# A change to a kernel

A Trainium2 kernel in raw Bass. Each change is traced through the code before it is run; then its result is given, and at the end why.

## The inputs

From the reference program:

~~~python
kernel_name = 'mk_cond_resid_d2_seqx_r4_aac9f7'
~~~

The reference program's inputs, by name, type and shape:

~~~text
x: float32 [8, 512, 256]
cond_256: float32 [8, 64]
L0_cond_Wqkv: float32 [768, 256]
L0_cond_bqkv: float32 [768]
L0_cond_Wout: float32 [256, 256]
L0_cond_bout: float32 [256]
L0_cond_Wc1: float32 [256, 320]
L0_cond_bc1: float32 [256]
L0_cond_Wc2: float32 [16, 256]
L0_cond_bc2: float32 [16]
L0_cond_We1: float32 [256, 64]
L0_cond_be1: float32 [256]
L0_cond_We2: float32 [256, 256]
L0_cond_be2: float32 [256]
L0_cond_ln_g: float32 [256]
L0_cond_ln_b: float32 [256]
L1_cond_rms_w: float32 [256]
L1_cond_wg_W: float32 [256, 8]
L1_cond_wg_b: float32 [8]
L1_cond_gg_W: float32 [64, 8]
L1_cond_gg_b: float32 [8]
L1_cond_W1: float32 [8, 256, 512]
L1_cond_b1: float32 [8, 512]
L1_cond_W2: float32 [8, 512, 512]
L1_cond_b2: float32 [8, 512]
L1_cond_W3: float32 [8, 512, 256]
L1_cond_b3: float32 [8, 256]
~~~

## The kernel

This version passes the check below. Parts that the changes do not touch are left out, as marked.

~~~python
from contextlib import ExitStack
import numpy as np
import concourse.bass as bass
from concourse import mybir
P = 128
B, S, E = 8, 512, 256
H, HD = 16, 16
CD = 64
NX, M = 8, 512
T = B * S
ET = E // P
TT = S // P
G = 4
# ... lines 14 to 17 left out
Q_PARTS = (0, 0, 1)
K_PARTS = (0, 1, 0)
STACK = HD * len(Q_PARTS)
ROW_HALF = P // 2
SHIFT_UNIT = 32768.0
PSCALE = 8.0
# ... lines 24 to 29 left out
CAP = T + TS
ROW = E + 16
VW = E + HD
CW, DEST = E, E + NX
PADS = (S + TS) // P
WEIGHTS = (ET + M // P) * M + M // P * E
LAYERS = {"w1": (0, M), "w2": (ET * M, M), "w3": ((ET + M // P) * M, E)}
HALF = WEIGHTS // 2
QUARTER = WEIGHTS // 4
WSCALE = 16.0
# ... lines 40 to 42 left out
I32 = mybir.dt.int32
ALU = mybir.AluOpType
ACT = mybir.ActivationFunctionType
X = mybir.AxisListType.X
# ... lines 47 to 63 left out
def program(nc, dram, out):
    with ExitStack() as ctx:
        def sb(name, shape, dt=F32):
            return ctx.enter_context(nc.sbuf_tensor(name, shape, dt))
# ... lines 68 to 75 left out
        parts_dram = nc.dram_tensor("parts_dram", [2, 2 * E, S], F16).ap()
# ... lines 77 to 83 left out
def after(engine, semaphore, count):
    if not (isinstance(count, int) and count == 0):
        engine.wait_ge(semaphore, count)
SHIFTS_AT = {14: (0, 1), 2: (1, 0), 6: (2, 0), 10: (3, 0)}
PLAN = {
    0: [("coh", 0, 0)],
    1: [("ot", 3, -1), ("v", 0, 1)],
    2: [("at", 1, -1), ("v", 1, 1)],
    3: [("v", 2, 1), ("op", 0, -1)],
# ... lines 93 to 113 stand in the diff
        return []
    i, ahead = SHIFTS_AT[s % SLOTS]
    b = s // SLOTS + ahead
    return [("mt", i, b)] if 0 <= b < B else []
def tasks(s):
    early = [(what, 0, 0) for what in SETUP_PLAN.get(s, [])]
    here = [(what, i, s // SLOTS + ahead) for what, i, ahead in PLAN[s % SLOTS]]
    return early + [t for t in here if 0 <= t[2] < B]
# ... lines 122 to 131 left out
def attention(nc, dram, banks, w, start, region, expert, first_row, raw, raw_in, xs, parts_dram, out):
    with ExitStack() as own:
        def sb(name, shape, dt=F32):
            return own.enter_context(nc.sbuf_tensor(name, shape, dt))
        def sem(name):
            return own.enter_context(nc.semaphore(name))
        wox, bvx = sb("wox", [P, ET, E + NX]), sb("bvx", [P, VW])
        w = dict(w, wo=wox[:, :, 0:E], bv=bvx[:, 0:E])
        w.update({n: sb("w_" + n, INPUTS[n]) for n in FIRST_LOADS + SECOND_LOADS + THIRD_LOADS if n not in w})
        high = {n: sb(n + "_hi", [P, ET, VW if n == "wv" else E], F16) for n in SPLIT}
# ... lines 142 to 148 stand in the diff
        fp, sq, fpT = sb("fp", [B, E]), sb("sq", [B, E]), sb("fpT", [P, ET, B])
        lg, st = sb("lg", [B, S]), sb("st", [B, 8])
        fa = sb("fa", [P, TT, B])
        ident = sb("ident16", [P, P], F16)
        ones, ones16, tri16 = sb("ones", [P, P]), sb("ones16", [P, P], F16), sb("tri16", [P, P], F16)
# ... lines 154 to 161 left out
        shift = sb("shift", [G, 2, S], F16)
# ... lines 163 to 165 left out
        z, ez = sb("z", [P, TT, H]), sb("ez", [P, TT, H])
        coh = sb("coh", [P, 2, TT, H])
        div, rdiv = sb("div", [P, TT, G]), sb("rdiv", [P, TT, G])
# ... lines 169 to 188 stand in the diff
        used, number = sb("used", [P, NO]), sb("number", [P, NO])
        owned = sb("owned", [P, NO, NX])
        x_in, xr_in = sem("x_in"), sem("xr_in")
        first_in, second_in, third_in, bias_in = sem("first_in"), sem("second_in"), sem("third_in"), sem("bias_in")
        w_high, w_low, wg_set, wgr_set, boc_set = sem("w_high"), sem("w_low"), sem("wg_set"), sem("wgr_set"), sem("boc_set")
        cleared, ones_set, bank_cleared, fields_set = sem("cleared"), sem("ones_set"), sem("bank_cleared"), sem("fields_set")
        max_set, field_exp, field_set = sem("max_set"), sem("field_exp"), sem("field_set")
        fp_set = sem("fp_set")
        x_hi, x_lo = sem("x_hi"), sem("x_lo")
        parts_high, parts_done = sem("parts_high"), sem("parts_done")
        parts_out, stack_in = sem("parts_out"), sem("stack_in")
        a_ready, a_read, b_ready, b_read = sem("a_ready"), sem("a_read"), sem("b_ready"), sem("b_read")
        mx_split, shift_in = sem("mx_split"), sem("shift_in")
        slots_free, out_copied = sem("slots_free"), sem("out_copied")
# ... lines 203 to 210 stand in the diff
        block = own.enter_context(nc.Block())
        def evicted(engine, t):
            side, no = USES[t]
            engine.wait_ge(misc_read[side], no + 1)
        @block.sync
        def _(sp):
            def load(names, done):
                for n in names:
                    sp.dma_start(w[n][tuple(slice(None) for _ in w[n].shape)], dram[n]).then_inc(done, 16)
            def load_x(b):
                sp.dma_start(xT[:, :, :], dram["xT"][:, :, b * S:(b + 1) * S]).then_inc(x_in, 16)
            def write_parts(b):
                sp.wait_ge(parts_done, 4 * b + 4)
# ... lines 224 to 239 stand in the diff
                    .then_inc(rows_kept, 16)
            def fill(end):
                sp.dma_start(xs[bass.ds(end, S + TS), :].rearrange("(p r) n -> p r n", r=PADS), pads[:, :, :])\
                    .then_inc(filled, 16)
            load_x(0)
            load(FIRST_LOADS, first_in)
            load(THIRD_LOADS, third_in)
# ... lines 247 to 254 stand in the diff
                        load_x(b + 3)
                    if 0 <= b - 1:
                        keep_rows(b - 1)
                    if 0 <= b < B:
                        sp.dma_start(xr[:, :, 0:E], dram["x"][:, b * TT:(b + 1) * TT, :]).then_inc(xr_in, 16)
                if at == 15 and 0 <= b + 2 < B:
                    write_parts(b + 2)
                if s == -1:
                    sp.wait_ge(fields_set, 1)
                    sp.dma_start(xs[NX * CAP:NX * CAP + TS, :].rearrange("(p r) n -> p r n", r=TS // P),
                                 pads[:, 0:TS // P, :]).then_inc(filled, 16)
                if s == 6 * SLOTS + 8:
                    for half in range(2):
                        sp.dma_start(raw[:, half, :], dram["we"][:, 0, half * HALF:(half + 1) * HALF]).then_inc(raw_in[half], 16)
                    for n in ("b1", "b2"):
                        sp.dma_start(w[n][:, :, :], dram[n]).then_inc(bias_in, 16)
                if s == (B - 1) * SLOTS + 12:
                    sp.wait_ge(ends_set, 1)
# ... lines 273 to 280 left out
        def _(pool):
# ... lines 282 to 292 left out
            def fade(i, b):
                evicted(pool, ("ot", 2 * i + 1, b))
                c = slice(i * E // 2, (i + 1) * E // 2)
                pool.wait_ge(fv_set, b + 1)
                nc.gpsimd.tensor_tensor(att[:, :, c], att[:, :, c], fv[:, :, c], ALU.add).then_inc(faded, 1)
            def field_values(b):
                evicted(pool, ("vs", 0, b))
                evicted(pool, ("fa", 0, 0))
# ... lines 301 to 315 stand in the diff
                    for t in range(TT):
                        pool.indirect_dma_start(out=xs, out_offset=bass.IndirectOffsetOnAxis(ap=slot[:, i, t:t + 1], axis=0),
                                                in_=rows[:, t, :], in_offset=None).then_inc(scattered, 16)
            nc.gpsimd.memset(ones[:, :], 1.0).then_inc(cleared, 1)
            nc.gpsimd.memset(v[:, :, :, 0:H, SUM:SUM + 1], 1.0).then_inc(cleared, 1)
# ... lines 321 to 326 stand in the diff
            nc.gpsimd.memset(pads[:, :, :], 0.0).then_inc(cleared, 1)
# ... lines 328 to 334 stand in the diff
            for s in range(FIRST, LAST):
                b, at = s // SLOTS, s % SLOTS
                if at == 1 and 0 <= b < B:
                    evicted(pool, ("coh", 0, b))
                    nc.gpsimd.tensor_scalar(z[:, :, :], z[:, :, :], -88.0, None, ALU.max).then_inc(z_ready, 1)
                if at == 2:
                    if 0 <= b - 1 < B:
                        fade(1, b - 1)
                    if 0 <= b < B:
# ... lines 344 to 361 stand in the diff
        def _(pe):
            def a_tile(s, n):
                h = s // TT % NG * G + head_of(n, True)
                at, par, no = s % TT, s // SLOTS % 2, s * G + n
                if no >= A_RING:
                    pe.wait_ge(a_read, no - A_RING + 1)
                if s % SLOTS == 0 and n == 0:
                    pe.wait_ge(stack_in, READS * (s // SLOTS + 1))
# ... lines 370 to 372 left out
            def b_tile(s, n):
                h = s // TT % NG * G + n
                at, par, no = s % TT, s // SLOTS % 2, s * G + n
                if no >= B_RING:
                    pe.wait_ge(b_read, no - B_RING + 1)
                if at == 0 and n == 0:
                    pe.wait_ge(shift_in, 32 * (s // TT + 1))
                r = slice(h % 2 * ROW_HALF, h % 2 * ROW_HALF + STACK + 1)
                nc.tensor.matmul(b_bank[no % B_RING][:, :], k[r, par, h // 2, at * P:(at + 1) * P], q[r, par, h // 2, :],
                                 start=True, stop=True).then_inc(b_ready, 1)
            def pv(s):
                g, jt, par = s // TT % NG, s % TT, s // SLOTS % 2
                pe.wait_ge(b_read, (s + 1) * G)
# ... lines 386 to 395 stand in the diff
                last.then_inc(slots_free, 1)
            def inputs_ready(t):
                what, i, b = t
                if what in ("pj", "c1", "v"):
# ... lines 400 to 406 stand in the diff
                elif what == "cond":
                    pe.wait_ge(second_in, 16 * len(SECOND_LOADS))
                elif what in ("wog", "gg"):
                    pe.wait_ge(boc_set, 2)
                    pe.wait_ge(wgr_set, 1)
                elif what == "fp":
                    evicted(pe, ("cond", 0, 0))
                elif what == "fpT":
                    pe.wait_ge(fp_set, 1)
                elif what == "field":
                    evicted(pe, ("fpT", 0, 0))
                    pe.wait_ge(third_in, 16 * len(THIRD_LOADS))
                elif what == "fa":
                    pe.wait_ge(field_set, 1)
                elif what == "coh":
                    evicted(pe, ("c1", 0, b))
# ... lines 423 to 433 stand in the diff
                    pe.wait_ge(faded, 2 * b + i + 1)
                elif what == "op":
                    evicted(pe, ("at", 0, b))
                    evicted(pe, ("at", 1, b))
                    evicted(pe, ("wog", 0, 0))
# ... lines 439 to 445 stand in the diff
                    done = nc.tensor.matmul(out_ap, a, c, start=(first and n == 0), stop=(last and n == 2),
                                            skip_group_check=True)
                return done
            def turned(m, src):
                for t in range(TT):
                    last = nc.tensor.transpose(m[:, t * P:(t + 1) * P], src(t), w["ident"][:, :])
                return last
            def product(t):
# ... lines 454 to 458 left out
                if what in ("pj", "c1"):
                    n = "wc1x" if what == "c1" else "wq" if i < ET else "wk"
                    f = slice(i % ET * P, (i % ET + 1) * P)
                    for e in range(ET):
                        last = thirds(m[:, :], high[n][:, e, f], low[n][:, e, f], x_high[:, b % 2, e, :], x_low[:, b % 2, e, :],
                                      e == 0, e == ET - 1, False)
                elif what == "v":
                    r = slice(i * P, (i + 1) * P)
                    for e in range(ET):
                        last = thirds(m[:, 0:VW], high["wv"][:, e, :], low["wv"][:, e, :], x_high[:, b % 2, e, r],
                                      x_low[:, b % 2, e, r], e == 0, e == ET - 1, True)
                elif what == "cond":
                    for f in range(ET):
                        nc.tensor.matmul(m[:, f * B:(f + 1) * B], w["we1"][:, f * P:(f + 1) * P], w["cT"][:, :],
                                         start=(f == 0), stop=True, skip_group_check=True)
                        last = nc.tensor.matmul(m[:, (ET + f) * B:(ET + f + 1) * B], w["wc1c"][:, f * P:(f + 1) * P],
                                                w["cT"][:, :], start=False, stop=True, skip_group_check=True)
                elif what == "wog":
# ... lines 477 to 480 left out
                    for e in range(ET):
                        last = nc.tensor.matmul(m[:, ET * NX:(ET + 1) * NX], bocr[:, e, :], wgr[:, e, :],
                                                start=False, stop=(e == ET - 1), skip_group_check=True)
                elif what == "gg":
                    for c in range(B):
                        last = nc.tensor.matmul(m[:, c * NX:(c + 1) * NX], crep[:, c, :], w["gg"][:, :],
                                                start=(c == 0), stop=True, skip_group_check=True)
                elif what == "fp":
                    for e in range(ET):
                        last = nc.tensor.matmul(m[0:B, 0:E], e1[:, e, :], w["we2"][:, e, :], start=(e == 0), stop=(e == ET - 1))
                elif what == "fpT":
                    for e in range(ET):
                        last = nc.tensor.transpose(m[:, e * B:(e + 1) * B], fp[:, e * P:(e + 1) * P], w["ident"][0:B, 0:B])
                elif what == "field":
                    for e in range(ET):
                        last = nc.tensor.matmul(m[0:B, :], fpT[:, e, :], w["pe"][:, e, :], start=(e == 0), stop=(e == ET - 1))
                elif what == "fa":
                    for t2 in range(TT):
                        last = nc.tensor.transpose(m[:, t2 * B:(t2 + 1) * B], lg[:, t2 * P:(t2 + 1) * P], w["ident"][0:B, 0:B])
                elif what == "coh":
                    for t2 in range(TT):
                        for e in range(ET):
                            last = nc.tensor.matmul(m[:, t2 * H:(t2 + 1) * H], hT[:, e, t2 * P:(t2 + 1) * P],
# ... lines 504 to 512 stand in the diff
                        last = nc.tensor.transpose(turned_shift[:, t2 * P:(t2 + 1) * P], mxp[:, i % 2, t2, :], ident[:, :])
                elif what == "ot":
                    last = turned(m, lambda t2: oT[:, t2 * P:(t2 + 1) * P])
                elif what == "at":
                    last = turned(m, lambda t2: att[:, t2, i * P:(i + 1) * P])
                elif what == "op":
                    for e in range(ET):
                        last = nc.tensor.matmul(m[:, 0:E + NX], attT[:, e, i * P:(i + 1) * P], wox[:, e, :],
                                                start=(e == 0), stop=(e == ET - 1))
                elif what == "count":
                    marks = both[:, :, :].rearrange("p t e -> p (t e)")
                    nc.tensor.matmul(m[:, 0:TT * NX], tri16[:, :], marks, start=True, stop=True, skip_group_check=True)
                    for t2 in range(1, TT + 1):
                        last = nc.tensor.matmul(m[:, t2 * NX:(TT + 1) * NX], ones16[:, :], marks[:, 0:(TT + 1 - t2) * NX],
                                                start=False, stop=(t2 == TT), skip_group_check=True)
                last.then_inc(misc_ready[side], 1)
# ... lines 529 to 544 left out
        def _(act):
            def ready(t):
                side, no = USES[t]
                act.wait_ge(misc_ready[side], no + 1)
                return misc[side], misc_read[side]
            def split_weights(n):
                act.wait_ge(*((first_in, 16 * len(FIRST_LOADS)) if n in FIRST_LOADS else (third_in, 16 * len(THIRD_LOADS))))
                nc.scalar.activation(high[n][:, :, 0:E], w[n][:, :, :], ACT.Copy, scale=PSCALE).then_inc(w_high, 1)
            def split_x(b):
# ... lines 554 to 557 left out
                nc.scalar.activation(x_high[:, b % 2, :, :], xT[:, :, :], ACT.Copy).then_inc(x_hi, 1)
            def take(t):
                what, i, b = t
                if what == "pj":
                    m, done = ready(t)
                    after(act, parts_done, 4 * b)
                    nc.scalar.activation(full[:, i, :], m[:, :], ACT.Identity, scale=1.0 / PSCALE,
                                         bias=w["bq" if i < ET else "bk"][:, i % ET:i % ET + 1]).then_inc(done, 1)
                elif what == "c1":
# ... lines 567 to 572 stand in the diff
                elif what == "cond":
                    m, done = ready(t)
                    for f in range(ET):
                        nc.scalar.activation(e1[:, f, :], m[:, f * B:(f + 1) * B], ACT.Relu, bias=w["be1"][:, f:f + 1])
                    for f in range(ET):
                        last = nc.scalar.activation(cbias[:, f, :], m[:, (ET + f) * B:(ET + f + 1) * B], ACT.Identity,
                                                    bias=w["bc1"][:, f:f + 1])
                    last.then_inc(done, 1)
                elif what == "field":
                    m, done = ready(t)
                    act.wait_ge(max_set, 1)
                    nc.scalar.activation(lg[:, :], m[0:B, :], ACT.Exp, bias=st[:, 5:6], accum_out=st[:, 6:7]).then_inc(done, 1)
            def copy_out(s):
                act.wait_ge(slots_free, s + 1)
                if s // TT > 0:
                    step = s // TT - 1
# ... lines 589 to 600 stand in the diff
                    if n == 0:
                        after(act, slots_free, max(s - TT + 1, 0))
                    act.wait_ge(b_ready, no + 1)
                    nc.scalar.activation(pr[:, s % TT, n, :], b_bank[no % B_RING][:, :], ACT.Exp, scale=SCALE).then_inc(b_read, 1)
            for n in SECOND_LOADS:
                act.dma_start(w[n][tuple(slice(None) for _ in w[n].shape)], dram[n]).then_inc(second_in, 16)
# ... lines 607 to 609 left out
            for s in range(FIRST, LAST):
                b, at = s // SLOTS, s % SLOTS
# ... lines 612 to 616 left out
                if at % TT == 0 and scored(s - 1):
                    copy_out(s - 1)
                if 4 <= at < 8 and 0 <= b - 1 < B:
# ... lines 620 to 632 stand in the diff
                    act.wait_ge(z_ready, b + 1)
                    nc.scalar.activation(ez[:, :, :], z[:, :, :], ACT.Exp, scale=-1.0).then_inc(ez_ready, 1)
                if at == 4 and 0 < b + 2 < B:
                    split_x(b + 2)
        @block.vector
        def _(dve):
            V = nc.vector
            n_link = [0]
            def chain(ins):
                n_link[0] += 1
                ins.then_inc(link, 1)
                dve.wait_ge(link, n_link[0])
            def reduce_head(s, n):
# ... lines 646 to 648 left out
                V.tensor_reduce(mx[:, g % 2, s % TT, c:c + 1], a_bank[no % A_RING][:, :], X, ALU.max).then_inc(a_read, 1)
            def split_maxima(g):
                dve.wait_ge(a_read, (g + 1) * TT * G)
                V.tensor_scalar(mxp[:, g % 2, :, :], mx[:, g % 2, :, :], -1.0 / SHIFT_UNIT, None, ALU.mult).then_inc(mx_split, 1)
            def newton(r, t, m):
                chain(V.tensor_tensor(t, r, r, ALU.mult))
                chain(V.scalar_tensor_tensor(t, t, -0.5, m, ALU.mult, ALU.mult))
                chain(V.scalar_tensor_tensor(r, t, 1.5, r, ALU.add, ALU.mult))
            def first_guess(r, t, m):
                chain(V.tensor_scalar(t.bitcast(I32), m.bitcast(I32), 1, None, ALU.arith_shift_right))
                chain(V.tensor_scalar(r.bitcast(I32), t.bitcast(I32), -1.0, float(0x5f3759df), ALU.mult, ALU.add))
            def take(t):
# ... lines 661 to 676 stand in the diff
                                          w["gate_b"][:, 0:1, :].to_broadcast([P, B, NX]), ALU.add))
                    V.tensor_tensor(gb, gb, w["gate_b"][:, 1:2, :].to_broadcast([P, B, NX]), ALU.add).then_inc(done, 1)
                    dve.wait_ge(done, no + 1)
                elif what == "fp":
                    chain(V.tensor_tensor(fp[:, :], m[0:B, 0:E], w["be2"][:, :], ALU.add))
                    chain(V.reduce_sum(st[:, 0:1], fp[:, :], axis=X))
                    V.tensor_scalar(st[:, 1:2], st[:, 0:1], 1.0 / E, None, ALU.mult).then_inc(done, 1)
                    dve.wait_ge(done, no + 1)
# ... lines 685 to 692 left out
                    V.tensor_tensor(fp[:, :], fp[:, :], w["ln_b"][:, :], ALU.add).then_inc(fp_set, 1)
# ... lines 694 to 713 left out
                elif what == "op":
# ... lines 715 to 717 left out
                    V.tensor_tensor(rows[:, i, 0:E + NX], m[:, 0:E + NX], xr[:, i, :], ALU.add).then_inc(done, 1)
                elif what == "count":
                    chain(V.tensor_tensor(row[:, :, :], start[:, None, :].to_broadcast([P, TT, NX]),
                                          m[:, 0:TT * NX].rearrange("p (t e) -> p t e", t=TT), ALU.add))
                    V.tensor_tensor(start[:, :], start[:, :], m[:, TT * NX:(TT + 1) * NX], ALU.add).then_inc(done, 1)
                    dve.wait_ge(done, no + 1)
                    if b == B - 2:
                        V.tensor_copy(iend[:, :], start[:, :]).then_inc(ends_set, 1)
                elif what == "ot":
                    dve.wait_ge(coh_set, b + 1)
                    o = m[:, :].rearrange("p (t h r) -> p t h r", t=TT, h=G)
                    chain(V.tensor_tensor(div[:, :, :], o[:, :, :, SUM], coh[:, b % 2, :, i * G:(i + 1) * G], ALU.mult))
                    chain(V.reciprocal(rdiv[:, :, :], div[:, :, :]))
                    V.tensor_tensor(att[:, :, i * G * HD:(i + 1) * G * HD].rearrange("p t (h d) -> p t h d", h=G),
                                    o[:, :, :, 0:HD], rdiv[:, :, :, None].to_broadcast([P, TT, G, HD]), ALU.mult)\
                        .then_inc(done, 1)
            def over_experts(a):
# ... lines 735 to 779 stand in the diff
                chain(V.tensor_scalar(icount[:, :], counted[:, :], float(TS - 1), None, ALU.add))
                chain(V.tensor_scalar(icount[:, :], icount[:, :], TS.bit_length() - 1, None, ALU.arith_shift_right))
                chain(V.tensor_copy(tiles[:, :], icount[:, :]))
                chain(V.tensor_scalar(tiles[:, :], tiles[:, :], 1.0, None, ALU.max))
                chain(V.tensor_copy(ends[:, :], tiles[:, :]))
                for e in range(1, NX):
                    chain(V.tensor_tensor(ends[:, e:e + 1], ends[:, e:e + 1], ends[:, e - 1:e], ALU.add))
# ... lines 787 to 793 left out
                chain(V.tensor_tensor(owned[:, :, :], w["count"][:, None, 0:NX].to_broadcast([P, NO, NX]),
                                      number[:, :, None].to_broadcast([P, NO, NX]), ALU.is_equal))
                chain(V.tensor_tensor(owned[:, :, :], owned[:, :, :], moved[:, None, :].to_broadcast([P, NO, NX]), ALU.mult))
                chain(V.reduce_sum(number[:, :], owned[:, :, :], axis=X))
                chain(V.tensor_scalar(used[:, :], w["count"][:, :], ends[:, NX - 1:NX], None, ALU.is_lt))
                chain(V.scalar_tensor_tensor(number[:, :], w["count"][:, :], float(TS), number[:, :], ALU.mult, ALU.subtract))
# ... lines 800 to 812 left out
            V.tensor_copy(crep[:, :, :], w["cT"][:, :, None].to_broadcast([CD, B, P])).then_inc(boc_set, 1)
            V.tensor_copy(bocr[:, :, :], w["boc"][:, :, None].to_broadcast([P, ET, P])).then_inc(boc_set, 1)
            for f in range(ET):
                chain(V.tensor_scalar(wgr[:, f, :], w["wg"][:, f, :], w["rms_w"][:, f:f + 1], None, ALU.mult))
            V.memset(sq[:, 0:1], 0.0).then_inc(wgr_set, 1)
            V.tensor_scalar(high["wv"][:, :, E:E + NX], wgr[:, :, :], PSCALE, None, ALU.mult).then_inc(wg_set, 1)
            dve.wait_ge(wg_set, 1)
# ... lines 820 to 826 stand in the diff
                b, at = s // SLOTS, s % SLOTS
                if s == -18:
                    split_weights("wc1x")
                    split_weights("wv")
                for t in shift_task(s):
                    split_maxima(t[2] * NG + t[1])
                if scored(s + LEAD):
                    reduce_head(s + LEAD, 0)
# ... lines 835 to 848 stand in the diff
    MT = M // P
    SUB = TS // P
    with ExitStack() as own:
        def sb(name, shape, dt=F32):
            return own.enter_context(nc.sbuf_tensor(name, shape, dt))
        def sem(name):
            return own.enter_context(nc.semaphore(name))
# ... lines 856 to 861 left out
        x_in, turned, x_hi, x_lo = sem("xt_in"), sem("xt_turned"), sem("x_hi"), sem("x_lo")
        made = [sem(f"layer{i}") for i in range(3)]
        full = [sem(f"full{i}") for i in range(2)]
        hi = [sem(f"hi{i}") for i in range(2)]
# ... lines 866 to 889 left out
        def _(sp):
            def load(i):
                row = sp.value_load(first_row[0:1, bass.ds(i, 1)], min_val=0, max_val=NX * CAP)
                sp.dma_start(x[:, :, :], xs[bass.ds(row, TS), 0:E].rearrange("(s p) e -> p s e", p=P)).then_inc(x_in, 16)
            def load_tag(i, par):
                row = sp.value_load(first_row[0:1, bass.ds(i, 1)], min_val=0, max_val=NX * CAP)
# ... lines 896 to 1096 left out
def kernel(**inputs):
# ... lines 1098 to 1102 left out
    for n, shape in INPUTS.items():
        assert list(arrays[n].shape) == shape, n
        dram[n] = nc.dram_tensor("in_" + n, shape, F32, kind="ExternalInput").ap()
# ... lines 1106 to 1121 left out
    dest = np.arange(T, dtype=np.float32).reshape(-1, P).T
# ... lines 1123 to 1152 left out
~~~

## The check

Each version is built for the chip and then run in the instruction-level simulator with its race detector on. The run must end, and the outputs must be finite and agree with the reference within bounds. A version can fail by a data race, a semaphore race, a deadlock, NaN or inf, wrong values, a read of memory that it has not written, or a refusal by the build. The simulator fills memory that was never written with NaN and refuses most reads of bytes that still belong to an earlier tile.

## Change 1, to the kernel above

~~~diff
--- before.py
+++ after.py
@@ -93,21 +93,21 @@
     4: [("op", 1, -1)],
     5: [("ot", 0, 0), ("op", 2, -1)],
     6: [("op", 3, -1)],
-    7: [("vs", 0, 0)],
+    7: [("vs", 0, 0), ("c1", 0, 1)],
     8: [("pj", 0, 2)],
     9: [("ot", 1, 0), ("v", 3, 1)],
     10: [("pj", 1, 2)],
-    11: [("at", 0, 0), ("count", 0, -1)],
-    12: [("pj", 2, 2)],
-    13: [("ot", 2, 0), ("c1", 0, 1)],
-    14: [("pj", 3, 2)],
+    11: [("at", 0, 0)],
+    12: [("pj", 2, 2), ("count", 0, -1)],
+    13: [("ot", 2, 0), ("pj", 3, 2)],
+    14: [],
     15: [("c1", 1, 1)],
 }
 SETUP_PLAN = {-17: ["cond", "wog"], -16: ["gg", "fp"], -12: ["fpT"], -11: ["field"], -9: ["fa"]}
-ROUTE_AT = {7: [0], 8: [1, 2], 9: [3], 10: [4], 11: [5]}
+ROUTE_AT = {(9, 0): 0, (10, 1): 1, (11, 0): 2, (11, 1): 3, (12, 0): 4, (13, 1): 5}
 SLOTS = NG * TT
 LEAD = 6
-FIRST, LAST = -28, B * SLOTS + 13
+FIRST, LAST = -28, B * SLOTS + 15
 READS = 16 * 2 * 2 * len(Q_PARTS)
 def shift_task(s):
     if s % SLOTS not in SHIFTS_AT:
@@ -142,7 +142,8 @@
         low = {n: sb(n + "_lo", [P, ET, VW if n == "wv" else E], F16) for n in SPLIT}
         wgr = sb("wgr", [P, ET, NX])
         bocr = sb("bocr", [P, ET, P])
-        crep = sb("crep", [CD, B, P])
+        early = sb("early", [P, B * P])
+        crep = early[0:CD, :].rearrange("c (b p) -> c b p", p=P)
         gbias = sb("gbias", [P, B, NX])
         cbias = sb("cbias", [P, ET, B])
         e1 = sb("e1", [P, ET, B])
@@ -169,20 +170,23 @@
         att = sb("att", [P, TT, E])
         attT = sb("attT", [P, ET, S])
         vsum, fv = sb("vsum", [P, E]), sb("fv", [P, TT, E])
+        vhalf = early[:, 0:2 * E].rearrange("p (t h d) -> p t h d", t=2, d=HD)
+        vpart = early[:, 2 * E:3 * E]
         xr = sb("xr", [P, TT, E + NX])
         rows = sb("rows", [P, TT, ROW])
         pads = sb("pads", [P, PADS, ROW])
         dest = sb("dest_rows", [P, T // P], I32)
-        slot = sb("slot", [P, 2, TT], I32)
+        slot, place = sb("slot", [P, 2, TT], I32), sb("place", [P, 2, TT])
         iend = sb("iend", [P, NX], I32)
         squared = sb("squared", [P, TT, E], BF16)
-        ssq, ms, rstd, t4 = (sb(n, [P, TT]) for n in ("ssq", "ms", "rstd", "t4"))
+        ssq, ms, rstd, power = (sb(n, [P, TT]) for n in ("ssq", "ms", "rstd", "power"))
+        best_logit, total, inverse, first_key, second_key = (
+            sb(n, [P, TT]) for n in ("best_logit", "total", "inverse", "first_key", "second_key"))
         top = sb("top", [P, 2, TT])
         hot = sb("hot", [P, 2, TT, NX])
-        logit, gate, left, key, row = (sb(n, [P, TT, NX]) for n in ("logit", "gate", "left", "key", "row"))
+        logit, gate, left, key, row, part = (sb(n, [P, TT, NX]) for n in ("logit", "gate", "left", "key", "row", "part"))
         both = sb("both", [P, TT, NX], F16)
         picked = sb("picked", [P, 2, TT, NX])
-        place = sb("place", [P, 2, TT])
         NO = TILES_MAX + 2
         icount = sb("icount", [P, NX], I32)
         counted, tiles, ends, moved = (sb(n, [P, NX]) for n in ("counted", "tiles", "ends", "moved"))
@@ -203,8 +207,11 @@
         misc_ready, misc_read = [sem("ready0"), sem("ready1")], [sem("read0"), sem("read1")]
         z_ready, ez_ready, coh_set = sem("z_ready"), sem("ez_ready"), sem("coh_set")
         fv_set, faded, xr_ready = sem("fv_set"), sem("faded"), sem("xr_ready")
-        squares, logits_set, gate_exp = sem("squares"), sem("logits_set"), sem("gate_exp")
+        squares, logit_link, logits_set, gate_exp = sem("squares"), sem("logit_link"), sem("logits_set"), sem("gate_exp")
+        best_set, hot_set, row_link, picked_set = sem("best_set"), sem("hot_set"), sem("row_link"), sem("picked_set")
+        v_set, vhalf_set, vpart_set = sem("v_set"), sem("vhalf_set"), sem("vpart_set")
         marked, placed, scattered = sem("marked"), sem("placed"), sem("scattered")
+        slot_set = sem("slot_set")
         rows_kept, ends_set, filled = sem("rows_kept"), sem("ends_set"), sem("filled")
         link = sem("link")
         a_bank, b_bank, pv_bank, misc = banks[0:3], banks[3:5], banks[5], banks[6:8]
@@ -224,16 +231,21 @@
                 for c in range(2):
                     sp.dma_start(parts_dram[c].rearrange("(i p) n -> p i n", p=P), parts[:, c, :, :])\
                         .then_inc(parts_out, 16)
-            def read_stacks(b):
+            def read_stacks(b, j):
                 sp.wait_ge(parts_out, 32 * (b + 1))
                 if b >= 2:
                     sp.wait_ge(b_ready, (b - 1) * SLOTS * G)
                 for half in range(2):
-                    for j in range(len(Q_PARTS)):
-                        r = slice(half * ROW_HALF + j * HD, half * ROW_HALF + (j + 1) * HD)
-                        for stack, c, first in ((q, Q_PARTS[j], 0), (k, K_PARTS[j], E)):
-                            here = parts_dram[c][first:first + E, :].rearrange("(i two d) n -> two d i n", two=2, d=HD)
-                            sp.dma_start(stack[r, b % 2, :, :], here[half]).then_inc(stack_in, 16)
+                    r = slice(half * ROW_HALF + j * HD, half * ROW_HALF + (j + 1) * HD)
+                    for stack, c, first in ((q, Q_PARTS[j], 0), (k, K_PARTS[j], E)):
+                        here = parts_dram[c][first:first + E, :].rearrange("(i two d) n -> two d i n", two=2, d=HD)
+                        sp.dma_start(stack[r, b % 2, :, :], here[half]).then_inc(stack_in, 16)
+            def store_shift(g, b):
+                evicted(sp, ("mt", g, b))
+                for half in range(2):
+                    r = half * ROW_HALF + STACK
+                    sp.dma_start(q[r:r + 1, b % 2, 2 * g:2 * g + 2, :], shift[2 * half:2 * half + 2, g % 2, :])\
+                        .then_inc(shift_in, 16)
             def keep_rows(b):
                 evicted(sp, ("op", 3, b))
                 sp.dma_start(out[b * S:(b + 1) * S, :].rearrange("(t p) e -> p t e", p=P), rows[:, :, 0:E])\
@@ -247,8 +259,10 @@
             sp.wait_ge(ones_set, 2)
             for s in range(FIRST, LAST):
                 b, at = s // SLOTS, s % SLOTS
-                if at == 1 and 0 <= b + 1 < B:
-                    read_stacks(b + 1)
+                for t in shift_task(s):
+                    store_shift(t[1], t[2])
+                if 1 <= at < 4 and 0 <= b + 1 < B:
+                    read_stacks(b + 1, at - 1)
                 if at == 7:
                     if 1 <= b + 3 < B:
                         sp.wait_ge(x_lo, b + 3)
@@ -301,15 +315,61 @@
                 after(pool, faded, 2 * b)
                 nc.gpsimd.tensor_tensor(fv[:, :, :], vsum[:, None, :].to_broadcast([P, TT, E]),
                                         fa[:, :, b:b + 1].to_broadcast([P, TT, E]), ALU.mult).then_inc(fv_set, 1)
+            def bias_values(i, b):
+                evicted(pool, ("v", i, b))
+                pool.wait_ge(boc_set, 3)
+                here = v[:, b % 2, i, :, 0:HD]
+                nc.gpsimd.tensor_tensor(here, here, bvx[:, :].rearrange("p (h d) -> p h d", d=HD), ALU.add).then_inc(v_set, 1)
+            def sum_values(b):
+                pool.wait_ge(v_set, TT * (b + 1))
+                evicted(pool, ("gg", 0, 0))
+                nc.gpsimd.tensor_tensor(vhalf[:, :, :, :], v[:, b % 2, 0:2, 0:H, 0:HD], v[:, b % 2, 2:4, 0:H, 0:HD], ALU.add)\
+                    .then_inc(vhalf_set, 1)
+                pool.wait_ge(vhalf_set, b + 1)
+                nc.gpsimd.tensor_tensor(vpart[:, :].rearrange("p (h d) -> p h d", d=HD), vhalf[:, 0, :, :], vhalf[:, 1, :, :],
+                                        ALU.add).then_inc(vpart_set, 1)
+            def scale_logits(b):
+                n = 3 * b
+                pool.wait_ge(squares, TT * (b + 1))
+                nc.gpsimd.tensor_scalar(ms[:, :], ssq[:, :], 1.0 / E, 1e-6, ALU.mult, ALU.add).then_inc(logit_link, 1)
+                pool.wait_ge(logit_link, n + 1)
+                nc.gpsimd.tensor_tensor(rstd[:, :], ms[:, :], power[:, :], ALU.pow).then_inc(logit_link, 1)
+                pool.wait_ge(logit_link, n + 2)
+                nc.gpsimd.tensor_tensor(logit[:, :, :], rows[:, :, E:E + NX], rstd[:, :, None].to_broadcast([P, TT, NX]),
+                                        ALU.mult).then_inc(logit_link, 1)
+                pool.wait_ge(logit_link, n + 3)
+                evicted(pool, ("gg", 0, 0))
+                nc.gpsimd.tensor_tensor(logit[:, :, :], logit[:, :, :], gbias[:, b:b + 1, :].to_broadcast([P, TT, NX]),
+                                        ALU.add).then_inc(logits_set, 1)
+            def lower_logits(b):
+                pool.wait_ge(best_set, b + 1)
+                nc.gpsimd.tensor_tensor(logit[:, :, :], logit[:, :, :], best_logit[:, :, None].to_broadcast([P, TT, NX]),
+                                        ALU.subtract).then_inc(logits_set, 1)
+            def mark(b):
+                pool.wait_ge(hot_set, b + 1)
+                nc.gpsimd.tensor_tensor(both[:, :, :], hot[:, 0, :, :], hot[:, 1, :, :], ALU.add).then_inc(marked, 1)
+            def weigh_rows(b):
+                n = 2 * b
+                pool.wait_ge(marked, b + 1)
+                nc.gpsimd.tensor_tensor(part[:, :, :], gate[:, :, :], inverse[:, :, None].to_broadcast([P, TT, NX]), ALU.mult)\
+                    .then_inc(row_link, 1)
+                evicted(pool, ("count", 0, b))
+                nc.gpsimd.tensor_tensor(picked[:, :, :, :], hot[:, :, :, :], row[:, None, :, :].to_broadcast([P, 2, TT, NX]),
+                                        ALU.mult).then_inc(picked_set, 1)
+                nc.gpsimd.tensor_copy(rows[:, :, DEST].bitcast(I32), dest[:, b * TT:(b + 1) * TT])
+                pool.wait_ge(row_link, n + 1)
+                nc.gpsimd.tensor_tensor(rows[:, :, CW:CW + NX], both[:, :, :], part[:, :, :], ALU.mult).then_inc(row_link, 1)
             def keep_gate_inputs(b):
                 pool.wait_ge(xr_in, 16 * (b + 1))
                 pool.wait_ge(third_in, 16 * len(THIRD_LOADS))
                 nc.gpsimd.tensor_tensor(xr[:, :, 0:E], xr[:, :, 0:E], w["bo"][:, None, :].to_broadcast([P, TT, E]), ALU.add)
-                for i in range(TT):
-                    evicted(pool, ("v", i, b))
+                pool.wait_ge(v_set, TT * (b + 1))
                 nc.gpsimd.tensor_copy(xr[:, :, E:E + NX], v[:, b % 2, :, H, 0:NX]).then_inc(xr_ready, 1)
             def scatter(b):
                 pool.wait_ge(placed, b + 1)
+                nc.gpsimd.tensor_copy(slot[:, :, :], place[:, :, :]).then_inc(slot_set, 1)
+                pool.wait_ge(slot_set, b + 1)
+                pool.wait_ge(row_link, 2 * b + 2)
                 if b == B - 1:
                     pool.wait_ge(filled, 16 * (NX + 1))
                 for i in range(2):
@@ -321,6 +381,7 @@
             nc.gpsimd.memset(rows[:, :, :], 0.0).then_inc(cleared, 1)
             nc.gpsimd.memset(ssq[:, :], 0.0).then_inc(cleared, 1)
             nc.gpsimd.memset(ones16[:, :], 1.0).then_inc(cleared, 1)
+            nc.gpsimd.memset(power[:, :], -0.5).then_inc(cleared, 1)
             nc.gpsimd.memset(bvx[:, E + NX:VW], 0.0).then_inc(cleared, 1)
             nc.gpsimd.memset(high["wv"][:, :, E + NX:VW], 0.0).then_inc(cleared, 1)
             nc.gpsimd.memset(low["wv"][:, :, E + NX:VW], 0.0).then_inc(cleared, 1)
@@ -328,7 +389,7 @@
             pool.wait_ge(second_in, 16 * len(SECOND_LOADS))
             nc.gpsimd.tensor_copy(ident[:, :], w["ident"][:, :]).then_inc(cleared, 1)
             nc.gpsimd.tensor_scalar(region[:, :], w["count"][:, 0:NX], float(CAP), None, ALU.mult).then_inc(cleared, 1)
-            pool.wait_ge(cleared, 11)
+            pool.wait_ge(cleared, 12)
             nc.gpsimd.tensor_copy(pads[:, :, DEST].bitcast(I32), w["pad_dest"][:, :]).then_inc(fields_set, 1)
             pool.wait_ge(third_in, 16 * len(THIRD_LOADS))
             nc.gpsimd.tensor_copy(tri16[:, :], w["tri"][:, :]).then_inc(cleared, 1)
@@ -344,18 +405,32 @@
                         pool.wait_ge(ez_ready, b + 1)
                         nc.gpsimd.tensor_scalar(coh[:, b % 2, :, :], ez[:, :, :], 1e-8 / KEEP, (1.0 + 1e-8) / KEEP,
                                                 ALU.mult, ALU.add).then_inc(coh_set, 1)
+                for t in tasks(s - 1):
+                    if t[0] == "v":
+                        bias_values(t[1], t[2])
                 if at == 5 and 0 <= b + 2 < B:
                     split_x(b + 2)
-                if at == 8 and 0 <= b < B:
-                    field_values(b)
+                if at == 6 and 0 <= b < B:
+                    sum_values(b)
+                if at == 8:
+                    if 0 <= b - 1 < B:
+                        scale_logits(b - 1)
+                    if 0 <= b < B:
+                        field_values(b)
                 for t in tasks(s - 1):
                     if t[0] == "pj":
                         split_projection(t[1], t[2])
-                if at == 9 and 0 <= b < B:
-                    keep_gate_inputs(b)
+                if at == 9 and 0 <= b - 1 < B:
+                    lower_logits(b - 1)
                 if at == 10 and 0 <= b < B:
                     fade(0, b)
+                if at == 11 and 0 <= b < B:
+                    keep_gate_inputs(b)
                 if at == 12 and 0 <= b - 1 < B:
+                    mark(b - 1)
+                if at == 13 and 0 <= b - 1 < B:
+                    weigh_rows(b - 1)
+                if at == 14 and 0 <= b - 1 < B:
                     scatter(b - 1)
             pool.wait_ge(scattered, 16 * 2 * TT * B)
         @block.tensor
@@ -386,10 +461,9 @@
                 if jt == 0:
                     after(pe, out_copied, s // TT)
                 if s % SLOTS == 0:
-                    pe.wait_ge(cleared, 11)
+                    pe.wait_ge(cleared, 12)
                     pe.wait_ge(bank_cleared, 1)
-                    for i in range(TT):
-                        evicted(pe, ("v", i, s // SLOTS))
+                    pe.wait_ge(v_set, TT * (s // SLOTS + 1))
                 for h in range(G):
                     last = nc.tensor.matmul(pv_bank[HW * h:HW * h + SUM + 1, :], v[:, par, jt, g * G + h, :], pr[:, jt, h, :],
                                             start=(jt == 0), stop=(jt == TT - 1), tile_position=(0, HW * h))
@@ -400,7 +474,7 @@
                     pe.wait_ge(x_lo, b + 1)
                 if what == "v":
                     pe.wait_ge(wg_set, 2)
-                    pe.wait_ge(cleared, 11)
+                    pe.wait_ge(cleared, 12)
                 if what in ("pj", "c1", "v"):
                     pe.wait_ge(w_low, 1 + SPLIT.index("wc1x" if what == "c1" else "wv" if what == "v" else
                                                       "wq" if i < ET else "wk"))
@@ -423,11 +497,10 @@
                     evicted(pe, ("c1", 1, b))
                     pe.wait_ge(third_in, 16 * len(THIRD_LOADS))
                 elif what == "vs":
-                    for t2 in range(TT):
-                        evicted(pe, ("v", t2, b))
+                    pe.wait_ge(vpart_set, b + 1)
                 elif what == "mt":
                     pe.wait_ge(mx_split, b * NG + i + 1)
-                    pe.wait_ge(cleared, 11)
+                    pe.wait_ge(cleared, 12)
                 elif what == "ot":
                     pe.wait_ge(out_copied, b * NG + i + 1)
                 elif what == "at":
@@ -439,7 +512,7 @@
                     pe.wait_ge(third_in, 16 * len(THIRD_LOADS))
                 elif what == "count":
                     pe.wait_ge(marked, b + 1)
-                    pe.wait_ge(cleared, 12)
+                    pe.wait_ge(cleared, 13)
             def thirds(out_ap, wh, wl, xh, xl, first, last, swap):
                 for n, (wp, xp) in enumerate(((wh, xh), (wl, xh), (wh, xl))):
                     a, c = (xp, wp) if swap else (wp, xp)
@@ -504,9 +577,7 @@
                                                     w["wc2"][:, e, :], start=(t2 == 0 and e == 0), stop=(e == ET - 1),
                                                     skip_group_check=True)
                 elif what == "vs":
-                    for t2 in range(TT):
-                        last = nc.tensor.matmul(m[:, 0:E].rearrange("p (h d) -> p h d", h=H), ones[:, :],
-                                                v[:, b % 2, t2, 0:H, 0:HD], start=(t2 == 0), stop=(t2 == TT - 1))
+                    last = nc.tensor.matmul(m[:, 0:E], ones[:, :], vpart[:, :], start=True, stop=True)
                 elif what == "mt":
                     turned_shift = m[0:G, 0:S // 2].bitcast(F16)
                     for t2 in range(TT):
@@ -567,6 +638,13 @@
                     m, done = ready(t)
                     nc.scalar.activation(hT[:, i, :], m[:, :], ACT.Tanh, scale=1.0 / PSCALE,
                                          bias=cbias[:, i, b:b + 1]).then_inc(done, 1)
+                elif what == "v":
+                    m, done = ready(t)
+                    if b >= 2:
+                        act.wait_ge(vhalf_set, b - 1)
+                        act.wait_ge(xr_ready, b - 1)
+                    nc.scalar.activation(v[:, b % 2, i, :, 0:HD], m[:, 0:VW].rearrange("p (h d) -> p h d", d=HD), ACT.Copy,
+                                         scale=1.0 / PSCALE).then_inc(done, 1)
                 elif what == "at":
                     m, done = ready(t)
                     nc.scalar.activation(attT[:, i, :], m[:, :], ACT.Copy).then_inc(done, 1)
@@ -589,12 +667,6 @@
                     side, no = USES["ot", step % NG, step // NG]
                     act.wait_ge(misc_ready[side], no + 1)
                 nc.scalar.activation(oT[:, :], pv_bank[:, :], ACT.Copy).then_inc(out_copied, 1)
-            def store_shift(g, b):
-                evicted(act, ("mt", g, b))
-                for half in range(2):
-                    r = half * ROW_HALF + STACK
-                    act.dma_start(q[r:r + 1, b % 2, 2 * g:2 * g + 2, :], shift[2 * half:2 * half + 2, g % 2, :])\
-                        .then_inc(shift_in, 16)
             def exps(s, ns):
                 for n in ns:
                     no = s * G + n
@@ -620,13 +692,11 @@
                     evicted(act, ("op", at - 4, b - 1))
                     nc.scalar.activation(squared[:, at - 4, :], rows[:, at - 4, 0:E], ACT.Square,
                                          accum_out=ssq[:, at - 4:at - 3]).then_inc(squares, 1)
-                if at == 9 and 0 <= b - 1 < B:
-                    act.wait_ge(logits_set, b)
+                if at == 10 and 0 <= b - 1 < B:
+                    act.wait_ge(logits_set, 2 * b)
                     nc.scalar.activation(gate[:, :, :], logit[:, :, :], ACT.Exp).then_inc(gate_exp, 1)
                 if scored(s):
                     exps(s, (2, 3))
-                for t in shift_task(s):
-                    store_shift(t[1], t[2])
                 for t in tasks(s):
                     take(t)
                 if at == 1 and 0 <= b < B:
@@ -661,16 +731,14 @@
                 what, i, b = t
                 side, no = USES[t]
                 m, done = misc[side], misc_read[side]
-                if what in ("pj", "c1", "at", "cond"):
+                if what in ("pj", "c1", "v", "at", "cond"):
                     return
                 dve.wait_ge(misc_ready[side], no + 1)
-                if what == "v":
-                    V.scalar_tensor_tensor(v[:, b % 2, i, :, 0:HD], m[:, 0:VW].rearrange("p (h d) -> p h d", d=HD), 1.0 / PSCALE,
-                                           bvx[:, :].rearrange("p (h d) -> p h d", d=HD), ALU.mult, ALU.add).then_inc(done, 1)
-                elif what == "wog":
+                if what == "wog":
                     V.tensor_copy(wox[:, :, E:E + NX], m[:, 0:ET * NX].rearrange("p (f e) -> p f e", f=ET))
                     V.tensor_copy(bvx[:, E:E + NX], m[:, ET * NX:(ET + 1) * NX]).then_inc(done, 1)
                     dve.wait_ge(done, no + 1)
+                    V.memset(sq[:, 1:2], 0.0).then_inc(boc_set, 1)
                 elif what == "gg":
                     gb = gbias[:, :, :]
                     chain(V.tensor_tensor(gb, m[:, 0:B * NX].rearrange("p (b e) -> p b e", b=B),
@@ -735,45 +803,33 @@
                 return a[:, :, None].to_broadcast([P, TT, NX])
             def numbers():
                 return w["count"][:, None, 0:NX].to_broadcast([P, TT, NX])
-            def best(i, src):
-                chain(V.tensor_reduce(top[:, i, :], src[:, :, :], X, ALU.max))
-                chain(V.tensor_tensor(key[:, :, :], src[:, :, :], over_experts(top[:, i, :]), ALU.is_lt))
-                chain(V.scalar_tensor_tensor(key[:, :, :], key[:, :, :], float(NX), numbers(), ALU.mult, ALU.add))
-                chain(V.tensor_reduce(t4[:, :], key[:, :, :], X, ALU.min))
             def route_batch(step, b):
                 if step == 0:
-                    dve.wait_ge(squares, TT * (b + 1))
-                    chain(V.tensor_scalar(ms[:, :], ssq[:, :], 1.0 / E, 1e-6, ALU.mult, ALU.add))
-                    first_guess(rstd[:, :], t4[:, :], ms[:, :])
-                    newton(rstd[:, :], t4[:, :], ms[:, :])
+                    dve.wait_ge(logits_set, 2 * b + 1)
+                    V.tensor_reduce(best_logit[:, :], logit[:, :, :], X, ALU.max).then_inc(best_set, 1)
                 elif step == 1:
-                    newton(rstd[:, :], t4[:, :], ms[:, :])
-                    newton(rstd[:, :], t4[:, :], ms[:, :])
+                    dve.wait_ge(gate_exp, b + 1)
+                    if b > 0:
+                        dve.wait_ge(row_link, 2 * b)
+                    chain(V.reduce_sum(total[:, :], gate[:, :, :], axis=X))
+                    V.reciprocal(inverse[:, :], total[:, :])
+                    chain(V.tensor_reduce(top[:, 0, :], gate[:, :, :], X, ALU.max))
                 elif step == 2:
-                    chain(V.tensor_tensor(logit[:, :, :], rows[:, :, E:E + NX], over_experts(rstd), ALU.mult))
-                    chain(V.tensor_tensor(logit[:, :, :], logit[:, :, :],
-                                          gbias[:, b:b + 1, :].to_broadcast([P, TT, NX]), ALU.add))
-                    chain(V.tensor_reduce(t4[:, :], logit[:, :, :], X, ALU.max))
-                    V.tensor_tensor(logit[:, :, :], logit[:, :, :], over_experts(t4), ALU.subtract).then_inc(logits_set, 1)
+                    chain(V.tensor_tensor(key[:, :, :], gate[:, :, :], over_experts(top[:, 0, :]), ALU.is_lt))
+                    chain(V.scalar_tensor_tensor(key[:, :, :], key[:, :, :], float(NX), numbers(), ALU.mult, ALU.add))
+                    chain(V.tensor_reduce(first_key[:, :], key[:, :, :], X, ALU.min))
                 elif step == 3:
-                    dve.wait_ge(gate_exp, b + 1)
-                    chain(V.reduce_sum(t4[:, :], gate[:, :, :], axis=X))
-                    chain(V.reciprocal(t4[:, :], t4[:, :]))
-                    chain(V.tensor_tensor(gate[:, :, :], gate[:, :, :], over_experts(t4), ALU.mult))
+                    chain(V.tensor_tensor(hot[:, 0, :, :], numbers(), over_experts(first_key), ALU.is_equal))
+                    chain(V.scalar_tensor_tensor(left[:, :, :], hot[:, 0, :, :], -2.0, gate[:, :, :], ALU.mult, ALU.add))
+                    chain(V.tensor_reduce(top[:, 1, :], left[:, :, :], X, ALU.max))
                 elif step == 4:
-                    best(0, gate)
-                    chain(V.tensor_tensor(hot[:, 0, :, :], numbers(), over_experts(t4), ALU.is_equal))
-                    chain(V.scalar_tensor_tensor(left[:, :, :], hot[:, 0, :, :], -2.0, gate[:, :, :], ALU.mult, ALU.add))
-                    best(1, left)
-                    chain(V.tensor_tensor(hot[:, 1, :, :], numbers(), over_experts(t4), ALU.is_equal))
-                    V.tensor_tensor(both[:, :, :], hot[:, 0, :, :], hot[:, 1, :, :], ALU.add).then_inc(marked, 1)
+                    chain(V.tensor_tensor(key[:, :, :], left[:, :, :], over_experts(top[:, 1, :]), ALU.is_lt))
+                    chain(V.scalar_tensor_tensor(key[:, :, :], key[:, :, :], float(NX), numbers(), ALU.mult, ALU.add))
+                    chain(V.tensor_reduce(second_key[:, :], key[:, :, :], X, ALU.min))
+                    V.tensor_tensor(hot[:, 1, :, :], numbers(), over_experts(second_key), ALU.is_equal).then_inc(hot_set, 1)
                 elif step == 5:
-                    chain(V.tensor_tensor(picked[:, :, :, :], hot[:, :, :, :],
-                                          row[:, None, :, :].to_broadcast([P, 2, TT, NX]), ALU.mult))
-                    chain(V.reduce_sum(place[:, :, :], picked[:, :, :, :], axis=X))
-                    V.tensor_copy(slot[:, :, :], place[:, :, :])
-                    V.tensor_tensor(rows[:, :, CW:CW + NX], both[:, :, :], gate[:, :, :], ALU.mult)
-                    V.tensor_copy(rows[:, :, DEST].bitcast(I32), dest[:, b * TT:(b + 1) * TT]).then_inc(placed, 1)
+                    dve.wait_ge(picked_set, b + 1)
+                    V.reduce_sum(place[:, :, :], picked[:, :, :, :], axis=X).then_inc(placed, 1)
             def tile_table():
                 end = start[:, :]
                 chain(V.tensor_tensor(counted[:, :], end, region[:, :], ALU.subtract))
@@ -820,7 +876,7 @@
             V.scalar_tensor_tensor(low["wv"][:, :, E:E + NX], wgr[:, :, :], PSCALE, high["wv"][:, :, E:E + NX],
                                    ALU.mult, ALU.subtract).then_inc(wg_set, 1)
             chain(V.tensor_copy(dest[:, :], w["dest"][:, :]))
-            dve.wait_ge(cleared, 11)
+            dve.wait_ge(cleared, 12)
             chain(V.tensor_copy(start[:, :], region[:, :]))
             dve.wait_ge(third_in, 16 * len(THIRD_LOADS))
             for s in range(FIRST, LAST):
@@ -835,14 +891,15 @@
                     reduce_head(s + LEAD, 1)
                 for t in shift_task(s):
                     take(t)
+                if (at, 0) in ROUTE_AT and 0 <= b - 1 < B:
+                    route_batch(ROUTE_AT[at, 0], b - 1)
                 if scored(s + LEAD):
                     reduce_head(s + LEAD, 2)
                     reduce_head(s + LEAD, 3)
                 for t in tasks(s):
                     take(t)
-                for step in ROUTE_AT.get(at, []):
-                    if 0 <= b - 1 < B:
-                        route_batch(step, b - 1)
+                if (at, 1) in ROUTE_AT and 0 <= b - 1 < B:
+                    route_batch(ROUTE_AT[at, 1], b - 1)
             tile_table()
 STREAMED = ["first"] + ["splits"] * (NX - 4) + ["last", "after"]
 def experts(nc, banks, dram, w, raw, split, raw_in, expert, first_row, xs, out):
~~~

### Trace

1. The hunks in order.
   - PLAN moves `c1 0` to slot 7, `pj 3` to 13 and `count` to 12. ROUTE_AT is keyed by slot and half. LAST becomes `B*SLOTS+15`.
   - `early` [P,1024] holds crep, vhalf (columns 0-511) and vpart (512-767).
   - power, best_logit, total, inverse, first_key, second_key and part are new.
   - New semaphores: logit_link, best_set, hot_set, row_link, picked_set, v_set, vhalf_set, vpart_set, slot_set.
   - SP: read_stacks is split by j over slots 1-3, and store_shift arrives from ACT.
   - Pool: v bias, value half sums, logit scaling, mark, weigh and the slot cast. One more memset raises cleared to 12/13.
   - PE: pv waits v_set, and vs is one matmul on vpart.
   - ACT: evicts v, and exponentiates gates in slot 10.
   - DVE: shorter routing steps.

2. Space. crep took 8*128*4 = 4096 bytes per partition, and `early` takes the same. New growth is about 80 bytes of [P,4] tiles plus 128 for part. Small.

3. Does `cleared` still count correctly? Old waits were 11, then 12 with tri16. The one new memset is power, before the waits, giving 12 and 13. Every printed wait moved.

4. Aliasing in `early`. Could vhalf overwrite crep before PE reads it? sum_values runs `evicted(pool, ("gg", 0, 0))`, so PE has finished with crep and DVE has evicted the product. vhalf(b+1) against the pool's read for vpart(b), and vpart(b+1) against PE's vs(b): field_values(b) in slot 8 waits `evicted(pool, ("vs", 0, b))`, and vs waited `vpart_set, b + 1`. Both are ordered before slot 6 of the next batch.

5. The v path. v(0,b+1) is produced in slot 1; ACT writes 17 heads of 16 columns from 272 fp32 of PSUM, inside a bank. Pool adds bvx in slot 2. Are bvx's last columns ready? E to E+NX come from wog; the memset incrementing boc_set to 3 follows DVE's `dve.wait_ge(done, no + 1)`. The tail columns are covered by Pool's own wait for cleared 12, and bv's load by Pool's third_in wait or by v's eviction (third_in through w_low). `sq[:, 1:2]` is only a carrier, and sq's later use is on the same FIFO engine past many link waits.

6. Reuse of v. For b=2, ACT waits vhalf_set 1 and xr_ready 1, both for batch 0. pv(0) is the third reader: PE issues v(0,2) at slot 17, after batch 0's last pv, and matmuls complete in program order, so misc_ready covers it. In-place bias is read only behind v_set 4(b+1), reached in slot 10 of b-1 and needed from slot 0 of b.

7. c1 half 0 in slot 7 writes hT[:,0] for b+1. hT has one copy; coh(b) reads it in slot 0, and PE runs coh before c1. For batch 0 this is s=-9, where cond (-17) and the wc1x split (-18) lie earlier. x_high of that batch was split before pj at -24. The line defining USES is left out, but it takes its order from PLAN.

8. SP's store_shift. ACT formerly had program order behind its exps; is q's row still protected? `evicted(sp, ("mt", g, b))` needs PE's transpose, which follows b tiles of batch b-2 on PE. Can increments of the next group satisfy the earlier `shift_in, 32*(s//TT+1)` wait? The next mt is two slots into the group (slot 2, while the tile wait is at slot 0), so PE passed that wait first. For group 0 of batch 1 at slot 14, the previous wait was at slot 12. Good.

9. Can SP stall a shift forever? Slot 15 `write_parts(b+2)` needs four parts; pj 3 runs in slot 13 and Pool splits it in slot 14, before scatter. Slots 1-3 issue 4 DMAs each: 12*16 = 192 = READS. Slot 7 waits on op 3 (slot 6) and x_lo from Pool slot 5. In B-1, slot 12 waits ends_set from count(B-2), taken by DVE in slot 12; it needs no later SP work. No cycle found.

10. Logits. Batch 0 in slot 24: squares 4, logit_link 1, 2, 3, logits_set 1. DVE (25, half 0) waits 1 and raises best_set 1. Pool slot 25 waits that and gives logits_set 2. ACT slot 26 waits 2*b=2. DVE (26, half 1) waits gate_exp 1. In the last batch b=B, ACT waits 16 = 2*8. ssq reuse: ACT waited for the lowered logits before the next squares, so ms was read. logit reuse: Pool waited hot_set, itself behind gate_exp.

11. Each Pool read of Pool output has a semaphore wait between (logit_link, marked, row_link, vhalf_set and slot_set among them); the Trainium skill's page on the GPSIMD engine demands one where a different core wrote the partitions, since cores are not ordered by program order. All operands are SBUF. Is `ALU.pow` legal with a tensor exponent there? The Trainium skill does not say; power is filled with -0.5 and waited by cleared. ms is at least 1e-6, so the result is finite.

12. Top-two chain. Step 4 in (12, half 0) raises hot_set; Pool slot 12 marks; PE count in slot 12 waits marked; DVE takes count after its step 4. Pool slot 13 waits the count eviction and raises picked_set; DVE (13, half 1) comes after its tasks. Pool slot 14 waits placed. s = 8*16+14 is the last trip of range(FIRST, B*SLOTS+15), so scatter(7) runs.

13. Overwrites between batches. inverse, hot and gate: DVE waits row_link 2b, while ACT's gate write follows Pool's lower(b), issued after part. both: Pool waited row_link 2b+2 after the count eviction. row: DVE's picked_set wait. picked: Pool's placed wait. place: the next picked_set follows slot_set. inverse's unmarked write is followed by chained work on FIFO DVE before hot_set.

14. slot is rewritten by Pool while earlier indirect DMAs might read it? placed(b+1) follows DVE's op writes to the single rows buffer; their scattered wait would be in left-out lines 715-717, whose need is unchanged. rows' untagged DEST copy precedes the last row_link increment, and each core finishes its share in order.

15. Values. Unnormalised gates lie in (0,1], so `-2.0` still excludes the first pick; index tie-breaking is intact, and part = gate/total restores the weight. `vs` over the half-summed vpart equals the sum over four tiles.

16. No printed line opens a fault. The riskiest new access is Pool's write into `early` over crep, closed by `evicted(pool, ("gg", 0, 0))`; after it comes SP's shift store, closed by the mt eviction. Residual doubt rests on the pow operand and left-out waits. The forecast is a pass.

Verdict before the run: it passes the check (chance of passing: 77 in 100).

### Result

The version passed the check.

## Why change 1 passed

A near version failed with a data race:

~~~text
RaceCondition: Single-core race (core 0)
WRITE(v) without proper synchronization with prior op READ(v) which is Pool instruction #58, but this WRITE is only synchronized with Pool instructions through #54.
Prior Instruction I-601 :  PL TensorCopy wait:S[v_set]>=4 out=[dt.float32@xr_set+256:[[1056, 128], [264, 4], [1, 8]]] in=[dt.float32@v_set+272:[[2312, 128], [289, 4], [1, 8]]]  update:S[xr_ready]++1
Current Instruction I-6152 : ACT Activation wait:S[ready0]>=23 out=[dt.float32@v_set:[[2312, 128], [17, 17], [1, 16]]] in=[dt.float32@bank6_set:[[512, 128], [1, 272]], 0, 0.125, 0] func=ActivationFunctionType.Copy  update:S[read0]++1
~~~

From that version to this one:

~~~diff
--- before.py
+++ after.py
@@ -641,4 +641,7 @@
                 elif what == "v":
                     m, done = ready(t)
+                    if b >= 2:
+                        act.wait_ge(vhalf_set, b - 1)
+                        act.wait_ge(xr_ready, b - 1)
                     nc.scalar.activation(v[:, b % 2, i, :, 0:HD], m[:, 0:VW].rearrange("p (h d) -> p h d", d=HD), ACT.Copy,
                                          scale=1.0 / PSCALE).then_inc(done, 1)
~~~

The easiest place to break is the two-slot buffer `v`. The change moves its eviction from DVE to ACT, while Pool reads each batch in `sum_values` and in `keep_gate_inputs`. Batch b reuses the half of batch b-2, and the PE result that ACT waits for does not prove that Pool's later copy to `xr` has completed.

The added `act.wait_ge(xr_ready, b - 1)` needs 1 at b=2, that is, batch 0's copy of `v[:, b % 2, :, H, 0:NX]` complete. `act.wait_ge(vhalf_set, b - 1)` names the half sums as well, though PE's `vs` had already waited for `vpart_set`, which Pool raises after them.

The near version lacks both. Its message names Pool I-601, the copy from `v_set+272` (head row 16 of 17 columns) behind `v_set` >= 4, so batch 0. ACT I-6152 writes `v_set` at offset 0, likely tile 0 of batch 2, and is ordered only through Pool #54 while the read is #58. The rule, from the code and the message, is that a rewrite must be ordered, directly or through other waits, after every reader's completion.

In the kernel before the change DVE did this write. Pool's copy then stood in slot 9, before `fade(0, b)` in slot 10, and PE's `at` 0 in slot 11 waits for `faded`, so the PE result for `v` of batch b+2 also followed the copy. The change moves the copy to slot 11, behind that fade, and this link is lost. The `op` branch cannot supply it, since `op` 0 of batch 0 runs at s=19 and `v` 0 of batch 2 at s=17. That the near race would corrupt data on a chip is not run.

The trace in hindsight. The forecast was right. Step 6 decided it: it named `vhalf_set` 1 and `xr_ready` 1 for b=2, the very waits the near version lacked. Step 16 ranked the write over `crep` as riskiest, whereas the near run shows that the ACT write of `v` depended on the added waits; its message reports only the reader that `xr_ready` covers. Recounts hold: 12*16 = 192 = `READS`, the `logits_set` wait 16 = 2*8, and five [P,4] tiles give 80 bytes. Steps 6 and 8 rest on the PE loop, which is left out; step 7 on the unseen `USES`; step 14 on a guessed scattered wait in the `op` branch. The pass settles, for the build and simulator only, step 11's doubt about `ALU.pow`, and step 9's doubt about a cycle.

To carry over. When the write that refills a double-buffered tile moves to another engine, or a reader moves to a later slot, list every reader of the old contents and check that the writer is ordered, directly or through other waits, after each one's completion, counted for batch b-2.
